# A change to a kernel

A Trainium2 kernel in raw Bass. Each change is traced through the code before it is run; then its result is given, and at the end why.

## The inputs

From the reference program:

~~~python
kernel_name = 'mk_hybrid_d1_jaxref_r4_7b71c8'
~~~

The reference program's inputs, by name, type and shape:

~~~text
L0_attn_a_x: float32 [8, 512, 256]
L0_attn_a_qkv_w: float32 [768, 256]
L0_attn_a_qkv_b: float32 [768]
L0_attn_a_out_w: float32 [256, 256]
L0_attn_a_out_b: float32 [256]
L0_attn_b_Wq: float32 [256, 256]
L0_attn_b_Wk: float32 [256, 256]
L0_attn_b_Wv: float32 [256, 256]
L0_attn_b_Wo: float32 [256, 256]
L0_ffn_Wq: float32 [256, 256]
L0_ffn_routers: float32 [255, 256]
L0_ffn_leaf_keys: float32 [256, 256]
L0_ffn_leaf_values: float32 [256, 256]
L0_ffn_Wout_w: float32 [256, 256]
L0_ffn_Wout_b: float32 [256]
~~~

## The kernel

This version passes the check below. Parts that the changes do not touch are left out, as marked.

~~~python
from contextlib import ExitStack
import numpy as np
import concourse.bass as bass
from concourse import mybir
F32 = mybir.dt.float32
BF16 = mybir.dt.bfloat16
ALU = mybir.AluOpType
ACT = mybir.ActivationFunctionType
AX_X = mybir.AxisListType.X
P = 128
BATCH, T, D = 8, 512, 256
HEADS = 16
DH = D // HEADS
PAIRS = DH // 2
TILES = T // P
KC = D // P
LEVELS = 8
LEAVES = 2 ** LEVELS
NODES = LEAVES - 1
EPS = 1e-5
THETA = 10000.0
SCALE = float(DH) ** -0.5
MASKED = -1e30
DMA = 16
GROUP = 4
GROUPS = HEADS // GROUP
COLS = 32
BLOCKS = P // COLS
VALUE = DH + 1
QUERY_PARTS = (0, 0, 0, 1, 1, 2)
KEY_PARTS = (0, 1, 2, 0, 1, 0)
SPLITS = len(QUERY_PARTS)
SPLIT_ROWS = SPLITS * DH
SHIFT_ROW = SPLIT_ROWS
STACK_ROWS = SPLIT_ROWS + 1
STEPS = GROUPS * TILES
SLOTS = STEPS * GROUP
GROUP_SLOTS = SLOTS // GROUPS
LEAD = 24
SHIFT_LAG = 2
MIX_LAG = 8
OUT_LAG = MIX_LAG + 1
TURN_LAG = MIX_LAG + 5
RING = 4
SCORE_BANKS = 3
PHASES = 2 * BATCH
AHEAD = 3
FINISH = (
    ("bias_input", 0, (), 1), ("bias_input", 1, (), 3),
    ("turn_attended", 0, (13,), 14), ("turn_attended", 1, (14,), 15),
    ("project_out", 0, (18, 19), 20), ("moments", 0, (), 21),
    ("project_out", 1, (21, 22), 23), ("moments", 1, (), 23), ("spread", 0, (), 24),
    ("normalize", 0, (), 27), ("normalize", 1, (), 28),
    ("turn_normed", 0, (30,), 31), ("turn_normed", 1, (31,), 32),
    ("gates", 0, (35, 37), 38), ("gates", 1, (38, 39), 40),
    ("leaves", 0, (), 42), ("leaves", 1, (), 43), ("leaves", 2, (), 44), ("leaves", 3, (), 45), ("leaves", 4, (), 46),
    ("turn_leaves", 0, (49,), 50), ("turn_leaves", 1, (53,), 54),
    ("mix", 0, (58, 59), 60), ("mix", 1, (61, 62), 63),
)
PREPARE = (
    ("moments", 0, (), 37 - SLOTS), ("moments", 1, (), 38 - SLOTS), ("spread", 0, (), 39 - SLOTS),
    ("normalize", 0, (), 47 - SLOTS), ("normalize", 1, (), 48 - SLOTS),
    ("turn_normed", 0, (50 - SLOTS,), 51 - SLOTS), ("turn_normed", 1, (54 - SLOTS,), 55 - SLOTS),
    ("heads_k", 0, (1, 2), 3), ("heads_k", 1, (3, 5), 6), ("heads_q", 0, (6, 7), 8), ("heads_q", 1, (10, 11), 12),
    ("values", 0, (26, 27), 28), ("values", 1, (43, 45), 46),
)
PREPARE_PLAIN = PREPARE + (
    ("high_k", 0, (), 3), ("rest_k", 0, (), 4), ("middle_k", 0, (), 5), ("low_k", 0, (), 6),
    ("high_k", 1, (), 6), ("rest_k", 1, (), 7), ("middle_k", 1, (), 8), ("low_k", 1, (), 9),
    ("high_q", 0, (), 8), ("rest_q", 0, (), 10), ("middle_q", 0, (), 11), ("low_q", 0, (), 12),
    ("high_q", 1, (), 12), ("rest_q", 1, (), 13), ("middle_q", 1, (), 14), ("low_q", 1, (), 15),
)
PREPARE_CAUSAL = PREPARE + (
    ("products_k", 0, (), 4), ("products_k", 1, (), 4), ("products_k", 2, (), 7), ("products_k", 3, (), 7),
    ("rotate_k", 0, (), 10), ("rotate_k", 1, (), 11), ("high_k", 0, (), 11), ("high_k", 1, (), 12),
    ("products_q", 0, (), 12), ("products_q", 1, (), 12), ("products_q", 2, (), 14), ("products_q", 3, (), 14),
    ("rest_k", 0, (), 12), ("rest_k", 1, (), 13), ("middle_k", 0, (), 13), ("middle_k", 1, (), 14),
    ("low_k", 0, (), 16), ("low_k", 1, (), 16), ("rotate_q", 0, (), 18), ("rotate_q", 1, (), 19),
    ("high_q", 0, (), 19), ("high_q", 1, (), 20), ("rest_q", 0, (), 20), ("rest_q", 1, (), 21),
    ("middle_q", 0, (), 21), ("middle_q", 1, (), 22), ("low_q", 0, (), 22), ("low_q", 1, (), 23),
)
PREPARE_FIRST = (
    ("moments", 0), ("spread", 0), ("normalize", 0), ("moments", 1), ("spread", 1), ("normalize", 1),
    ("turn_normed", 0), ("turn_normed", 1), ("heads_k", 0), ("heads_k", 1), ("high_k", 0), ("heads_q", 0),
    ("high_k", 1), ("heads_q", 1), ("rest_k", 0), ("rest_k", 1), ("middle_k", 0), ("high_q", 0), ("middle_k", 1),
    ("high_q", 1), ("low_k", 0), ("low_k", 1), ("rest_q", 0), ("rest_q", 1), ("middle_q", 0), ("middle_q", 1),
    ("low_q", 0), ("low_q", 1), ("values", 0), ("values", 1),
)
FINISH_LAST = (
    ("turn_attended", 0), ("turn_attended", 1), ("project_out", 0), ("moments", 0), ("spread", 0),
    ("project_out", 1), ("normalize", 0), ("moments", 1), ("spread", 1), ("normalize", 1), ("turn_normed", 0),
    ("gates", 0), ("turn_normed", 1), ("gates", 1),
    ("leaves", 0), ("leaves", 1), ("leaves", 2), ("leaves", 3), ("leaves", 4),
    ("leaves", 5), ("leaves", 6), ("leaves", 7), ("leaves", 8), ("leaves", 9),
    ("turn_leaves", 0), ("mix", 0), ("turn_leaves", 1), ("mix", 1),
)
LEAF_LEVELS = ((0, 1, 2, 3), (4, 5), (6,), (7,), (7,))
BANK_STEPS = ("turn_attended", "project_out", "turn_normed", "gates", "turn_leaves", "mix", "heads_k", "heads_q",
              "values")
PLAIN_DMAS, CAUSAL_DMAS = 2 * SPLITS, 4 * SPLITS
EVENTS = (
    "scores_full", "max_done", "shift_row", "shift_sent0", "shift_sent1", "keyed_full",
    "exp_done", "causal_done", "mixed_done", "out_ready", "out_turned", "inverse_done", "attended",
    "moments_done", "spread_done", "variance", "rstd", "normed", "turned_full", "turned", "added_full",
    "x_ready", "biased", "gates_full", "gates", "level_done", "heads_full", "raw_ready", "product_done",
    "rotated", "high", "rest", "middle", "low", "values_full", "values_ready", "stacked0", "stacked1",
    "x_loaded", "x_again", "moved", "kept", "stored",
)
def causal(n):
    return n >= PHASES - AHEAD or (n >= AHEAD and n % 2 == AHEAD % 2)
def element(n):
    if n >= PHASES - AHEAD:
        return n - PHASES + BATCH
    return n if n < AHEAD else (n - AHEAD) // 2 + (0 if causal(n) else AHEAD)
def alone(n):
    return n < 0 or n >= PHASES
def tiles(i, n):
    return range(2 * i, 2 * i + 2) if alone(n) else range(TILES)
def ready_late(m):
    return m in (1, AHEAD, PHASES - 1)
def work_of(n):
    if n > 0:
        yield from ((slots, slot, step, i, n - 1) for step, i, slots, slot in FINISH)
    for m in range(max(n + 1, 1), min(n + 3, PHASES)):
        for step, i, slots, slot in PREPARE_CAUSAL if causal(m) else PREPARE_PLAIN:
            slots, slot = [(max(at, 0) if ready_late(m) else at) + SLOTS * (m - 1 - n) for at in slots], \
                (max(slot, 0) if ready_late(m) else slot) + SLOTS * (m - 1 - n)
            if 0 <= slot < SLOTS:
                yield slots, slot, step, i, m
def schedule(n):
    due = {}
    for _, slot, step, i, m in sorted(work_of(n), key=lambda w: w[1]):
        due.setdefault(slot, []).append((step, i, m))
    return due
def matmul_schedule(n):
    due = {}
    for slots, _, step, i, m in sorted(work_of(n), key=lambda w: w[1]):
        for part, slot in enumerate(slots):
            due.setdefault(slot, []).append((step, i, m, part))
    return due
def score_unit(n, slot):
    n, unit = n + (slot + LEAD) // SLOTS, (slot + LEAD) % SLOTS
    return n, unit, unit // 16, unit % 16 // TILES, unit % TILES
def score_bank(n, unit):
    return (unit + n % 2) % SCORE_BANKS
def units_since(n, unit):
    before = [(p, u) for p in (n - 1, n) for u in range(SLOTS) if (p, u) < (n, unit)]
    return next(i for i, (p, u) in enumerate(reversed(before)) if score_bank(p, u) == score_bank(n, unit))
def shift_due(n, unit):
    return unit % 16 == SHIFT_LAG and 16 < n * SLOTS + unit < PHASES * SLOTS + 16
def out_due(n, slot):
    if slot % GROUP_SLOTS == (GROUP_SLOTS - GROUP + TURN_LAG) % GROUP_SLOTS and (n > 0 or slot >= TURN_LAG):
        return (slot // GROUP_SLOTS - (1 if TURN_LAG >= GROUP else 0)) % GROUPS
    return None
def work_banks():
    uses = [(step, i, 0, -1) for step, i in PREPARE_FIRST if step in BANK_STEPS]
    for n in range(PHASES + 1):
        for slot in range(-LEAD if n == 0 else 0, SLOTS if n < PHASES else 0):
            if slot >= 0:
                if out_due(n, slot) is not None:
                    uses.append(("turn_out", n, slot))
                uses += [(step, i, m, n) for step, i, m, part in matmul_schedule(n).get(slot, ()) if part == 0]
    uses.append(("turn_out", PHASES, 0))
    uses += [(step, i, PHASES - 1, PHASES) for step, i in FINISH_LAST if step in BANK_STEPS]
    return {use: at % 2 for at, use in enumerate(uses)}
class Count:
    def __init__(self):
        self.n = dict.fromkeys(EVENTS, 0)
        self.last_read = {}
    def add(self, event, times=1):
        self.n[event] += times
    def some(self, event, back=0):
        return self.n[event] > back
    def of(self, event, back=0):
        return self.n[event] - back
    def next(self, event):
        self.add(event)
        return self.of(event)
def build(nc, x, w, out):
    with ExitStack() as ctx:
        def sb(name, shape, dt=F32):
            return ctx.enter_context(nc.sbuf_tensor(name, shape, dt))
        def bank(name, shape):
            return ctx.enter_context(nc.psum_tensor(name, shape, F32))
        def sem(name):
            return ctx.enter_context(nc.semaphore(name))
        weights = {k: sb(k, [P, KC, D]) for k in ("a_q", "a_k", "a_v", "a_o", "b_q", "b_k", "b_v", "b_o")}
        gate_w = sb("gate_w", [P, KC, D])
        leaf_w = sb("leaf_w", [P, KC, D])
        head_bias = {k: sb(k, [P, 2]) for k in ("a_q_bias", "a_k_bias")}
        wide_bias = {k: sb(k, [P, D]) for k in ("a_v_bias", "a_o_bias")}
        cosine = sb("cosine", [P, T])
        sine = sb("sine", [P, T])
        ident = sb("ident", [P, P])
        mask_b = sb("mask_b", [P, T], BF16)
        minus_half = sb("minus_half", [P, TILES])
        x_in = sb("x_in", [P, TILES, D])
        x_again = sb("x_again", [P, TILES, D])
        x_plain = sb("x_plain", [P, TILES, D])
        x_moved = sb("x_moved", [P, TILES, D])
        x_kept = sb("x_kept", [P, TILES, D])
        x_causal = sb("x_causal", [P, TILES, D])
        q_stack = [sb(f"q_stack{s}", [P, HEADS, T], BF16) for s in range(2)]
        k_stack = [sb(f"k_stack{s}", [P, HEADS, T], BF16) for s in range(2)]
        v_flat = [sb(f"v_ones{s}", [P, TILES * HEADS * VALUE + COLS - VALUE]) for s in range(2)]
        def values_of(s):
            return v_flat[s][:, 0:TILES * HEADS * VALUE].rearrange("p (t h d) -> p t h d", t=TILES, h=HEADS)
# ... lines 208 to 216 left out
        inverse = sb("inverse", [P, TILES, GROUP])
        moments = sb("moments", [P, TILES, 6])
        spread = sb("spread", [P, TILES, 2])
        variance = sb("variance", [P, TILES])
        rstd = sb("rstd", [P, TILES])
        def tiles_of(i):
            return scratch[:, i, :].rearrange("p (t n) -> p t n", t=TILES)
        def halves_of(i):
            return scratch[:, i, :].rearrange("p (c n) -> p c n", c=2)
        def staged(i, n):
            room = (x_kept, x_causal)[i // 2][:, 2 * (i % 2):2 * (i % 2) + 2, :].rearrange("p t n -> p (t n)")
            return room[:, 0:KC * n].rearrange("p (k n) -> p k n", k=KC)
        normed_block, tanh_gates, leaf_probs = tiles_of(0), tiles_of(0), [tiles_of(1), tiles_of(2)]
        raw = dict(k=halves_of(0), q=halves_of(3))
        by_cos, by_sin = halves_of(1), halves_of(2)
        normed_heads = tiles_of(4)
        def rest_of(which, m):
            return halves_of(1) if which == "q" and not causal(m) else halves_of(4)
        ps_max = [bank(f"ps_max{i}", [P, T]) for i in range(SCORE_BANKS)]
        ps_key = [bank(f"ps_key{i}", [P, T]) for i in range(2)]
        ps_out = bank("ps_out", [P, T])
        ps_work = [bank(f"ps_work{i}", [P, T]) for i in range(2)]
        bank_of = {use: ps_work[i] for use, i in work_banks().items()}
        def by_tile(bank):
            return bank[:, :].rearrange("p (t n) -> p t n", t=2)
        def by_head(bank):
            return bank[:, :].rearrange("p (q j c) -> p q j c", q=TILES, j=GROUP)
        on = {name: sem(name) for name in EVENTS}
        first_loaded = sem("first_loaded")
        fold_loaded = sem("fold_loaded")
        rest_loaded = sem("rest_loaded")
        zeroed = sem("zeroed")
        constants = sem("constants")
        ones_made = sem("ones_made")
        ones_set = sem("ones_set")
        fold_full = sem("fold_full")
        leaf_sum = sem("leaf_sum")
        folded = sem("folded")
        FIRST = ("a_k", "a_q", "a_v", "a_k_bias", "a_q_bias", "a_v_bias")
        FOLD = ("ffn_q", "routers", "leaf_values", "ffn_o", "ffn_bias")
        REST = ("a_o", "b_q", "b_k", "b_v", "b_o", "a_o_bias", "cosine", "sine")
        block = ctx.enter_context(nc.Block())
        def load_weight(eng, name, loaded):
            by_rows = lambda ap: ap.rearrange("(k p) n -> p k n", p=P)
            if name in weights:
                dst, src = weights[name][:, :, :], by_rows(w[name])
            elif name in head_bias:
                dst, src = head_bias[name][:, :], w[name]
            elif name in wide_bias:
                dst, src = wide_bias[name][:, :], w[name].partition_broadcast(P)
            elif name == "ffn_bias":
                dst, src = attended[:, 0, :], w[name].partition_broadcast(P)
            elif name in ("cosine", "sine"):
                dst, src = (cosine if name == "cosine" else sine)[:, :], w[name]
            else:
                at = FOLD.index(name)
                dst, src = staged(at, w[name].shape[1]), by_rows(w[name])
            eng.dma_start(dst, src).then_inc(loaded, DMA)
        def program(core, steps, opening, closing):
            def phase(n):
                due = schedule(n)
                for slot in range(SLOTS):
                    core(n, slot)
                    for step, i, m in due.get(slot, ()):
                        if step in steps:
                            steps[step](m, i, n, bank_of.get((step, i, m, n)))
            for step, i in PREPARE_FIRST:
                if step in steps:
                    steps[step](0, i, -1, bank_of.get((step, i, 0, -1)))
            opening()
            for n in range(PHASES):
                phase(n)
            closing()
            for step, i in FINISH_LAST:
                if step in steps:
                    steps[step](PHASES - 1, i, PHASES, bank_of.get((step, i, PHASES - 1, PHASES)))
        def stream(m, n):
            if n >= m:
                return x_causal if causal(m) else x_plain
            return x_in if not causal(m) else x_moved if m < PHASES - 1 else x_plain
        def kept(m):
            return x_kept if m < PHASES - 2 else x_moved if m < PHASES - 1 else x_plain
        @block.sync
        def _(sp):
            count = Count()
            def one(tensor, e):
                return tensor[e].rearrange("(t p) d -> p t d", p=P)
            def load_x(m):
                if count.some("normed"):
                    sp.wait_ge(on["normed"], count.of("normed"))
                    sp.nop(nofuse=True)
                sp.dma_start(x_in[:, :, :], one(x, element(m))).then_inc(on["x_loaded"], DMA)
            def load_again(m):
                if count.some("x_ready"):
                    sp.wait_ge(on["x_ready"], count.of("x_ready"))
                    sp.nop(nofuse=True)
                sp.dma_start(x_again[:, :, :], one(x, element(m))).then_inc(on["x_again"], DMA)
            def core(n, slot):
                if slot == 0:
                    if n > 0:
                        count.add("keyed_full", SLOTS)
                    else:
                        load_x(1)
                if slot == 10 and n + 2 < PHASES and not causal(n + 2):
                    load_x(n + 2)
                if slot == 40 and not causal(n):
                    load_again(n)
            def stack(m, which, part):
                dst = (q_stack if which == "q" else k_stack)[m % 2]
                held = on["stacked0"] if m % 2 == 0 else on["stacked1"]
                for r, holds in enumerate(QUERY_PARTS if which == "q" else KEY_PARTS):
                    if holds == part and causal(m):
                        for c in range(2):
                            rows = slice(r + SPLITS * PAIRS * c, r + SPLITS * PAIRS * (c + 1), SPLITS)
                            sp.dma_start(dst[rows, :, :], parts[which][part][:, c, :]).then_inc(held, DMA)
                    elif holds == part:
                        sp.dma_start(dst[r:SPLIT_ROWS:SPLITS, :, :], parts[which][part][:, :, :]).then_inc(held, DMA)
            def stack_high(which):
                def step(m, i, n, bank):
                    count.add("high")
                    if i == 0:
                        return
                    if count.some("keyed_full"):
                        sp.wait_ge(on["keyed_full"], count.of("keyed_full"))
                        sp.nop(nofuse=True)
                    sp.wait_ge(on["high"], count.of("high"))
                    sp.nop(nofuse=True)
                    stack(m, which, 0)
                return step
            def stack_middle(which):
                def step(m, i, n, bank):
                    count.add("middle")
                    if i == 1:
                        sp.wait_ge(on["middle"], count.of("middle"))
                        sp.nop(nofuse=True)
                        stack(m, which, 1)
                return step
            def stack_low(which):
                def step(m, i, n, bank):
                    count.add("low")
                    if i == 1:
                        sp.wait_ge(on["low"], count.of("low"))
                        sp.nop(nofuse=True)
                        stack(m, which, 2)
                return step
            def normalize(m, i, n, bank):
                count.add("normed")
            def move():
                sp.wait_ge(on["x_ready"], count.of("x_ready"))
                sp.nop(nofuse=True)
                sp.wait_ge(on["normed"], count.of("normed"))
                sp.nop(nofuse=True)
                if count.some("kept"):
                    sp.wait_ge(on["kept"], count.of("kept") * DMA)
                    sp.nop(nofuse=True)
                sp.dma_start(x_moved[:, :, :], x_plain[:, :, :]).then_inc(on["moved"], DMA)
                count.add("moved")
            def keep():
                sp.wait_ge(on["x_ready"], count.of("x_ready"))
                sp.nop(nofuse=True)
                sp.wait_ge(on["moved"], count.of("moved") * DMA)
                sp.nop(nofuse=True)
                sp.dma_start(x_kept[:, :, :], x_moved[:, :, :]).then_inc(on["kept"], DMA)
                count.add("kept")
            def project_out(m, i, n, bank):
                count.add("x_ready")
                if i == 1 and causal(m) and n < PHASES - AHEAD:
                    keep()
                    move()
            def mix(m, i, n, bank):
# ... lines 387 to 389 left out
                if i == 1 and m < 2:
                    move()
                if causal(m) and (i == 1 or alone(n)):
                    sp.wait_ge(on["x_ready"], count.of("x_ready"))
                    sp.nop(nofuse=True)
# ... lines 395 to 398 left out
            def opening():
                pass
            def closing():
                pass
# ... lines 403 to 411 left out
            program(core, dict(high_k=stack_high("k"), middle_k=stack_middle("k"),
                                          low_k=stack_low("k"), high_q=stack_high("q"),
                                          middle_q=stack_middle("q"), low_q=stack_low("q"),
                                          normalize=normalize, project_out=project_out, mix=mix),
                    opening, closing)
            sp.wait_ge(on["stored"], count.of("stored") * DMA)
        @block.gpsimd
        def _(pool):
# ... lines 420 to 438 left out
            def send_shift(n, slot):
                n, unit, g, _, _ = score_unit(n, slot)
                if not shift_due(n, unit):
                    return
                n, g = (n, g - 1) if g else (n - 1, GROUPS - 1)
# ... lines 444 to 464 left out
            def add_bias(dst, i, bias):
                two = dst[:, 2 * i:2 * i + 2, :]
                row = wide_bias[bias][:, :].unsqueeze(1).broadcast_to([P, 2, D])
                pool.tensor_tensor(two, two, row, ALU.add).then_inc(on["biased"], 1)
            def bias_input(m, i, n, bank):
                if not causal(m):
                    if i == 0:
                        pool.wait_ge(on["x_again"], count.next("x_again") * DMA)
                        pool.nop(nofuse=True)
                    add_bias(x_again, i, "a_o_bias")
            def spread_step(m, i, n, bank):
                pool.wait_ge(on["variance"], count.next("variance"))
                pool.nop(nofuse=True)
                some = slice(tiles(i, n)[0], tiles(i, n)[-1] + 1)
                pool.tensor_tensor(rstd[:, some], variance[:, some], minus_half[:, some], ALU.pow)\
                    .then_inc(on["rstd"], 1)
            def normalize(m, i, n, bank):
                count.add("normed")
            def products(which):
                def step(m, i, n, bank):
                    if not causal(m):
                        return
                    c = i // 2
# ... lines 488 to 497 left out
            def heads(m, i, n, bank):
                if not causal(m):
                    count.add("raw_ready")
            def rotate(m, i, n, bank):
                if causal(m):
                    count.add("rotated")
            def low_part(which):
                def step(m, i, n, bank):
                    if m == 0 and which == "k" and i == 0:
                        pool.wait_ge(ones_set, 2 * DMA)
                    pool.wait_ge(on["middle"], count.next("middle"))
                    pool.nop(nofuse=True)
                    pool.tensor_tensor(parts[which][2][:, i, :], rest_of(which, m)[:, i, :], parts[which][1][:, i, :],
                                       ALU.subtract).then_inc(on["low"], 1)
                return step
            def opening():
                pool.wait_ge(rest_loaded, DMA * len(REST))
                for slot in range(-LEAD, 0):
                    send_shift(0, slot)
            def closing():
                pass
            program(core, dict(bias_input=bias_input, spread=spread_step, normalize=normalize,
                                            heads_k=heads, heads_q=heads,
                                            products_k=products("k"), products_q=products("q"),
                                            rotate_k=rotate, rotate_q=rotate, low_k=low_part("k"),
                                            low_q=low_part("q")), opening, closing)
        @block.scalar
        def _(act):
            count = Count()
            act.wait_ge(first_loaded, DMA * len(FIRST))
            def core(n, slot):
# ... lines 529 to 538 left out
                ended = (GROUP_SLOTS - GROUP + OUT_LAG) % GROUP_SLOTS
                if slot % GROUP_SLOTS == ended and (n > 0 or slot >= GROUP_SLOTS):
                    copy_out((slot // GROUP_SLOTS - 1) % GROUPS, OUT_LAG // GROUP)
            def copy_out(g, begun):
                act.wait_ge(on["mixed_done"], count.of("mixed_done", begun))
                act.activation(out_raw[g % 2][:, :], ps_out[:, :], ACT.Copy).then_inc(on["out_ready"], 1)
            def opening():
                pass
            def closing():
                copy_out(GROUPS - 1, 0)
            def turn(m, i, n, bank):
                act.wait_ge(on["turned_full"], count.next("turned_full"))
                dst = turned_heads if n < m else turned_block
                act.activation(dst[:, :, 2 * P * i:2 * P * i + 2 * P],
                               bank[:, :].rearrange("p (k n) -> p k n", k=KC), ACT.Copy).then_inc(on["turned"], 1)
            def gates(m, i, n, bank):
                act.wait_ge(on["gates_full"], count.next("gates_full"))
                act.activation(tanh_gates[:, 2 * i:2 * i + 2, 0:NODES], by_tile(bank)[:, :, 0:NODES], ACT.Tanh,
                               scale=0.5).then_inc(on["gates"], 1)
            def heads(which):
                def step(m, i, n, bank):
                    act.wait_ge(on["heads_full"], count.next("heads_full"))
                    dst = raw[which][:, i, :]
                    if causal(m):
                        act.activation(dst, bank[:, :], ACT.Copy).then_inc(on["raw_ready"], 1)
                    else:
                        act.activation(dst, bank[:, :], ACT.Identity,
                                       bias=head_bias[f"a_{which}_bias"][:, i:i + 1]).then_inc(on["raw_ready"], 1)
                    count.add("raw_ready")
                return step
            def high_part(which):
                def step(m, i, n, bank):
                    if causal(m):
                        act.wait_ge(on["rotated"], count.next("rotated"))
                    else:
                        act.wait_ge(on["raw_ready"], count.of("raw_ready"))
                    act.activation(parts[which][0][:, i, :], raw[which][:, i, :], ACT.Copy).then_inc(on["high"], 1)
                return step
            def middle_part(which):
                def step(m, i, n, bank):
                    act.wait_ge(on["rest"], count.next("rest"))
                    act.activation(parts[which][1][:, i, :], rest_of(which, m)[:, i, :], ACT.Copy)\
                       .then_inc(on["middle"], 1)
                return step
            def values(m, i, n, bank):
                count.add("values_full")
                if causal(m):
                    act.wait_ge(on["values_full"], count.of("values_full"))
                    act.activation(values_of(m % 2)[:, 2 * i:2 * i + 2, :, 0:DH],
                                   by_tile(bank).rearrange("p t (h d) -> p t h d", h=HEADS), ACT.Copy)\
                       .then_inc(on["values_ready"], 1)
            program(core, dict(turn_attended=turn, turn_normed=turn, turn_leaves=turn, gates=gates,
                                           heads_k=heads("k"), heads_q=heads("q"), high_k=high_part("k"),
                                           high_q=high_part("q"), middle_k=middle_part("k"),
                                           middle_q=middle_part("q"), values=values), opening, closing)
        @block.vector
        def _(dve):
            count = Count()
            def largest(n, slot):
                n, unit, g, j, qt = score_unit(n, slot)
                if n < PHASES:
                    keys = P * (qt + 1) if causal(n) else T
                    dve.wait_ge(on["scores_full"], count.next("scores_full"))
                    src, dst = ps_max[score_bank(n, unit)][:, 0:keys], neg_max[g % 2][:, TILES * j + qt:TILES * j + qt + 1]
                    if causal(n):
                        dve.tensor_tensor_reduce(out=src, in0=src, in1=mask_b[:, T - keys:], scale=-1.0,
                                                 scalar=-MASKED, op0=ALU.add, op1=ALU.min, accum_out=dst)\
                           .then_inc(on["max_done"], 1)
                    else:
                        dve.tensor_reduce(out=dst, in_=src, axis=AX_X, op=ALU.max, negate=True)\
                           .then_inc(on["max_done"], 1)
                    count.add("max_done")
                if shift_due(n, unit):
                    h = (g + 1) % 2
                    sent = on["shift_sent0"] if h == 0 else on["shift_sent1"]
                    dve.wait_ge(on["max_done"], count.of("max_done", SHIFT_LAG + 1 if n < PHASES else 0))
                    if count.some(f"shift_sent{h}"):
                        dve.wait_ge(sent, count.of(f"shift_sent{h}") * DMA)
                    count.add(f"shift_sent{h}", BLOCKS)
                    dve.transpose(shift_rows[h][:, :], neg_max[h][:, :]).then_inc(on["shift_row"], 1)
            def divide(g, bank):
                turned = by_head(bank)
                if count.some("attended"):
                    dve.wait_ge(on["attended"], count.of("attended"))
                count.add("attended")
                dve.wait_ge(on["out_turned"], count.next("out_turned"))
                dve.reciprocal(inverse[:, :, :], turned[:, :, :, DH]).then_inc(on["inverse_done"], 1)
                dve.wait_ge(on["inverse_done"], count.next("inverse_done"))
                dst = attended[:, :, GROUP * DH * g:GROUP * DH * (g + 1)].rearrange("p q (j d) -> p q j d", j=GROUP)
                dve.tensor_tensor(dst, turned[:, :, :, 0:DH],
                                  inverse[:, :, :].unsqueeze(3).broadcast_to([P, TILES, GROUP, DH]), ALU.mult)\
                   .then_inc(on["attended"], 1)
            def core(n, slot):
                largest(n, slot)
                if out_due(n, slot) is not None:
                    divide(out_due(n, slot), bank_of["turn_out", n, slot])
            def opening():
                dve.wait_ge(constants, 6)
                dve.wait_ge(fold_loaded, DMA * len(FOLD))
                dve.wait_ge(fold_full, 1)
                for c in range(KC):
                    dve.tensor_copy(gate_w[:, c, 0:NODES], ps_max[c][:, 0:NODES]).then_inc(folded, 1)
                    dve.tensor_tensor(leaf_w[:, c, :], ps_key[c][:, 0:D], attended[:, 0, :], ALU.add)\
                       .then_inc(leaf_sum, 1)
                dve.wait_ge(leaf_sum, KC)
                dve.tensor_scalar(leaf_w[:, :, :], leaf_w[:, :, :], 2.0 ** -LEVELS, None, ALU.mult).then_inc(folded, 1)
                for slot in range(-LEAD, 0):
                    largest(0, slot)
            def closing():
                divide(GROUPS - 1, bank_of["turn_out", PHASES, 0])
            def add(m, i, bank, src):
                two = slice(2 * i, 2 * i + 2)
                dst = x_causal if causal(m) else x_plain
                dve.wait_ge(on["added_full"], count.next("added_full"))
                dve.tensor_tensor(dst[:, two, :], by_tile(bank), src[:, two, :], ALU.add).then_inc(on["x_ready"], 1)
                count.add("x_ready")
            def project_out(m, i, n, bank):
                if i == 0 and causal(m):
                    dve.wait_ge(on["kept"], count.of("kept") * DMA)
                    dve.wait_ge(on["stored"], count.next("stored") * DMA)
                elif not causal(m):
                    dve.wait_ge(on["biased"], count.next("biased"))
                    if i == 0 and count.some("moved"):
                        dve.wait_ge(on["moved"], count.of("moved") * DMA)
                add(m, i, bank, kept(m) if causal(m) else x_again)
                if i == 1 and causal(m) and n < PHASES - AHEAD:
                    count.add("kept")
                    count.add("moved")
            def mix(m, i, n, bank):
                add(m, i, bank, stream(m, n))
                if i == 1 and m < 2:
                    count.add("moved")
                    count.add("kept", m)
            def moments_step(m, i, n, bank):
                src = stream(m, n)
                if src is x_in and i == 0:
                    dve.wait_ge(on["x_loaded"], count.next("x_loaded") * DMA)
                elif src is x_moved and i == 0:
                    dve.wait_ge(on["moved"], count.of("moved") * DMA)
                elif n >= m or m == PHASES - 1:
                    dve.wait_ge(on["x_ready"], count.of("x_ready"))
                for t in (2 * i, 2 * i + 1):
                    last = dve.bn_stats(moments[:, t, :], src[:, t, :])
                last.then_inc(on["moments_done"], 1)
                count.add("moments_done")
            def spread_step(m, i, n, bank):
                dve.wait_ge(on["moments_done"], count.of("moments_done"))
                dve.nop(nofuse=True)
                some = tiles(i, n)
                for t in some:
                    last = dve.bn_aggr(spread[:, t, :], moments[:, t, :])
                last.then_inc(on["spread_done"], 1)
                dve.wait_ge(on["spread_done"], count.next("spread_done"))
                some = slice(some[0], some[-1] + 1)
                dve.tensor_scalar(variance[:, some], spread[:, some, 1], EPS, None, ALU.add)\
                   .then_inc(on["variance"], 1)
            def normalize(m, i, n, bank):
                src = stream(m, n)
                if i == 0 or alone(n):
                    dve.wait_ge(on["rstd"], count.next("rstd"))
                if i == 0:
                    if n < m and count.some("low"):
                        dve.wait_ge(on["low"], count.of("low"))
                    elif n >= m and count.some("rest"):
                        dve.wait_ge(on["rest"], count.of("rest"))
                dst = normed_heads if n < m else normed_block
                for t in (2 * i, 2 * i + 1):
                    last = dve.tensor_scalar(dst[:, t, :], src[:, t, :], spread[:, t, 0:1], rstd[:, t:t + 1],
                                             ALU.subtract, ALU.mult)
                last.then_inc(on["normed"], 1)
            def leaves(m, i, n, bank):
                some, i = tiles(i // len(LEAF_LEVELS), n), i % len(LEAF_LEVELS)
                if i == 0:
                    count.add("gates", len(some) // 2)
                    dve.wait_ge(on["gates"], count.of("gates"))
                    dve.wait_ge(on["low"], count.of("low"))
                some = slice(some[0], some[-1] + 1)
                for level in LEAF_LEVELS[i]:
                    nodes = 2 ** level
                    gate = tanh_gates[:, some, nodes - 1:2 * nodes - 1]
                    above = leaf_probs[(level + 1) % 2][:, some, 0:nodes]
                    below = leaf_probs[level % 2][:, some, 0:2 * nodes].rearrange("p t (n s) -> p t n s", s=2)
                    left, right = level < LEVELS - 1 or i == 3, level < LEVELS - 1 or i == 4
                    if level == 0:
                        dve.tensor_scalar(below[:, :, :, 0], gate, -1.0, 1.0, ALU.mult, ALU.add)
                        last = dve.tensor_scalar(below[:, :, :, 1], gate, 1.0, None, ALU.add)
                    else:
                        dve.wait_ge(on["level_done"], count.of("level_done"))
                        if left:
                            last = dve.scalar_tensor_tensor(out=below[:, :, :, 0], in0=gate, scalar=1.0, in1=above,
                                                            op0=ALU.subtract, op1=ALU.mult, reverse0=True)
                        if right:
                            last = dve.scalar_tensor_tensor(out=below[:, :, :, 1], in0=gate, scalar=1.0, in1=above,
                                                            op0=ALU.add, op1=ALU.mult)
                    last.then_inc(on["level_done"], 1)
                    count.add("level_done")
            def rotate(which):
                def step(m, i, n, bank):
                    if not causal(m):
                        return
                    if i == 0:
                        count.add("product_done", 4)
                        dve.wait_ge(on["product_done"], count.of("product_done"))
                        dve.tensor_tensor(raw[which][:, 0, :], by_cos[:, 0, :], by_sin[:, 1, :], ALU.subtract)\
                           .then_inc(on["rotated"], 1)
                    else:
                        dve.tensor_tensor(raw[which][:, 1, :], by_sin[:, 0, :], by_cos[:, 1, :], ALU.add)\
                           .then_inc(on["rotated"], 1)
                return step
            def rest_part(which):
                def step(m, i, n, bank):
                    dve.wait_ge(on["high"], count.next("high"))
                    if which == "q" and causal(m):
                        dve.wait_ge(on["low"], count.of("low"))
                    dve.tensor_tensor(rest_of(which, m)[:, i, :], raw[which][:, i, :], parts[which][0][:, i, :],
                                      ALU.subtract).then_inc(on["rest"], 1)
                    count.add("rest")
                return step
            def low_step(m, i, n, bank):
                count.add("low")
            def values(m, i, n, bank):
                dst = values_of(m % 2)[:, 2 * i:2 * i + 2, :, 0:DH]
                src = by_tile(bank).rearrange("p t (h d) -> p t h d", h=HEADS)
                if m == 0 and i == 0:
                    dve.wait_ge(first_loaded, DMA * len(FIRST))
                count.add("values_full")
                if not causal(m):
                    dve.wait_ge(on["values_full"], count.of("values_full"))
                    bias = wide_bias["a_v_bias"][:, :].rearrange("p (h d) -> p h d", h=HEADS).unsqueeze(1)
                    dve.tensor_tensor(dst, src, bias.broadcast_to([P, 2, HEADS, DH]), ALU.add)\
                       .then_inc(on["values_ready"], 1)
            program(core, dict(project_out=project_out, mix=mix, moments=moments_step, spread=spread_step,
                                           normalize=normalize, leaves=leaves, rotate_k=rotate("k"),
                                           rotate_q=rotate("q"), rest_k=rest_part("k"), rest_q=rest_part("q"),
                                           low_k=low_step, low_q=low_step, values=values),
                    opening, closing)
        @block.tensor
        def _(pe):
            count = Count()
            def take(bank, event):
                if bank.name in count.last_read:
                    read, n = count.last_read[bank.name]
                    pe.wait_ge(on[read], count.of(read, count.n[read] - n))
                count.add(event)
                count.last_read[bank.name] = event, count.n[event]
# ... lines 784 to 799 left out
            def ahead(n, slot):
                n, unit, g, j, qt = score_unit(n, slot)
                if n < PHASES:
                    scores(n, unit, g, j, qt)
            def by_key(n, slot):
# ... lines 805 to 817 left out
            def mixed(n, step, begun):
# ... lines 819 to 830 left out
                for j in range(GROUP):
                    at = VALUE * (HEADS * kb + GROUP * g + j)
                    last = pe.matmul(ps_out[COLS * j:COLS * j + COLS, q0:T], v_flat[n % 2][:, at:at + COLS],
                                     probs[step % RING][:, j, q0:T], start=(kb == 0), stop=(kb == TILES - 1),
                                     tile_position=(0, COLS * j))
                last.then_inc(on["mixed_done"], 1)
            def turn_out(g, begun, bank):
                pe.wait_ge(on["out_ready"], count.of("out_ready", begun))
                take(bank, "attended")
                for qt in range(TILES):
                    last = pe.transpose(bank[:, P * qt:P * qt + P], out_raw[g % 2][:, P * qt:P * qt + P], ident[:, :])
                last.then_inc(on["out_turned"], 1)
            def core(n, slot):
                ahead(n, slot)
                if out_due(n, slot) is not None:
                    turn_out(out_due(n, slot), 1, bank_of["turn_out", n, slot])
                by_key(n, slot)
                if slot % GROUP == MIX_LAG % GROUP:
                    step = (slot - MIX_LAG) // GROUP
                    if step >= 0:
                        mixed(n, step, MIX_LAG - GROUP + 1)
                    elif n > 0:
                        mixed(n - 1, step + STEPS, MIX_LAG - GROUP + 1)
            def opening():
# ... lines 855 to 865 left out
                pe.wait_ge(ones_set, 2 * DMA)
                for slot in range(-LEAD, 0):
                    ahead(0, slot)
            def closing():
                for late in range(MIX_LAG // GROUP):
                    step = STEPS - MIX_LAG // GROUP + late
                    mixed(PHASES - 1, step, SLOTS - GROUP * (step + 1))
                turn_out(GROUPS - 1, 0, bank_of["turn_out", PHASES, 0])
            def turn_tiles(src, i, bank):
                take(bank, "turned")
                for k in range(KC):
                    for t in range(2):
                        last = pe.transpose(by_tile(bank)[:, k, P * t:P * t + P], src[:, 2 * i + t, P * k:P * k + P],
                                            ident[:, :])
                last.then_inc(on["turned_full"], 1)
            def turn_attended(m, i, n, bank, parts):
                pe.wait_ge(on["attended"], count.of("attended"))
                turn_tiles(attended, i, bank)
            def turn_normed(m, i, n, bank, parts):
                pe.wait_ge(on["normed"], count.next("normed"))
                turn_tiles(normed_heads if n < m else normed_block, i, bank)
            def turn_leaves(m, i, n, bank, parts):
                if i == 0 or alone(n):
                    count.add("level_done", LEVELS + 1)
                    pe.wait_ge(on["level_done"], count.of("level_done"))
                turn_tiles(leaf_probs[(LEVELS - 1) % 2], i, bank)
            def rows(turned, weight, i, bank, width, read, parts, full):
                if 0 in parts:
                    pe.wait_ge(on["turned"], count.of("turned"))
                    take(bank, read)
                for t in parts:
                    tile = slice(P * (2 * i + t), P * (2 * i + t + 1))
                    for k in range(KC):
                        last = pe.matmul(by_tile(bank)[:, t, 0:width], turned[:, k, tile], weight[:, k, 0:width],
                                         start=(k == 0), stop=(k == KC - 1))
                if 1 in parts:
                    last.then_inc(on[full], 1)
            def project_out(m, i, n, bank, parts):
                rows(turned_block, weights["b_o" if causal(m) else "a_o"], i, bank, D, "x_ready", parts, "added_full")
            def gates(m, i, n, bank, parts):
                rows(turned_block, gate_w, i, bank, NODES, "gates", parts, "gates_full")
            def mix(m, i, n, bank, parts):
                rows(turned_block, leaf_w, i, bank, D, "x_ready", parts, "added_full")
            def values(m, i, n, bank, parts):
                rows(turned_heads, weights["b_v" if causal(m) else "a_v"], i, bank, D, "values_ready", parts, "values_full")
            def heads(which):
                def step(m, i, n, bank, parts):
                    weight = weights[("b_" if causal(m) else "a_") + which]
                    if 0 in parts:
                        pe.wait_ge(on["turned"], count.of("turned"))
                        take(bank, "raw_ready")
                    for k in parts:
                        last = pe.matmul(bank[:, :], weight[:, k, P * i:P * i + P], turned_heads[:, k, :],
                                         start=(k == 0), stop=(k == KC - 1))
                    if 1 in parts:
                        last.then_inc(on["heads_full"], 1)
                return step
            steps = dict(turn_attended=turn_attended, turn_normed=turn_normed, turn_leaves=turn_leaves,
                         project_out=project_out, gates=gates, mix=mix, values=values,
                         heads_k=heads("k"), heads_q=heads("q"))
            whole = range(2)
            for step, i in PREPARE_FIRST:
                if step in steps:
                    steps[step](0, i, -1, bank_of[step, i, 0, -1], whole)
            opening()
            for n in range(PHASES):
                due = matmul_schedule(n)
                for slot in range(SLOTS):
                    core(n, slot)
                    for step, i, m, part in due.get(slot, ()):
                        steps[step](m, i, n, bank_of[step, i, m, n], (part,))
            closing()
            for step, i in FINISH_LAST:
                if step in steps:
                    steps[step](PHASES - 1, i, PHASES, bank_of[step, i, PHASES - 1, PHASES], whole)
def by_pairs(weight):
    inner = weight.shape[1:]
    return np.moveaxis(weight.reshape((HEADS, PAIRS, 2) + inner), (0, 1, 2), (2, 1, 0)).reshape((D,) + inner)
def by_dims(weight):
    inner = weight.shape[1:]
    return np.moveaxis(weight.reshape((HEADS // 2, 2, DH) + inner), (0, 1, 2), (2, 0, 1)).reshape((D,) + inner)
def rope_tables():
    rates = np.float32(THETA) ** (-(np.float32(2.0) * np.arange(PAIRS, dtype=np.float32)) / np.float32(DH))
    angles = np.repeat(rates.astype(np.float32), HEADS)[:, None] * np.arange(T, dtype=np.float32)[None, :]
    return np.cos(angles).astype(np.float32), np.sin(angles).astype(np.float32)
def kernel(**inputs):
# ... lines 952 to 967 left out
    w = {n[3:]: nc.dram_tensor(n, v.shape, F32, kind="ExternalInput").ap() for n, v in arrays.items()}
    out = nc.dram_tensor("out", (BATCH, T, D), F32, kind="ExternalOutput").ap()
# ... lines 970 to 972 left out
~~~

## The check

Each version is built for the chip and then run in the instruction-level simulator with its race detector on. The run must end, and the outputs must be finite and agree with the reference within bounds. A version can fail by a data race, a semaphore race, a deadlock, NaN or inf, wrong values, a read of memory that it has not written, or a refusal by the build. The simulator fills memory that was never written with NaN and refuses most reads of bytes that still belong to an earlier tile.

## Change 1, to the kernel above

~~~diff
--- before.py
+++ after.py
@@ -36,7 +36,7 @@
 STEPS = GROUPS * TILES
 SLOTS = STEPS * GROUP
 GROUP_SLOTS = SLOTS // GROUPS
-LEAD = 24
+LEAD = 28
 SHIFT_LAG = 2
 MIX_LAG = 8
 OUT_LAG = MIX_LAG + 1
@@ -79,6 +79,11 @@
     ("high_q", 0, (), 19), ("high_q", 1, (), 20), ("rest_q", 0, (), 20), ("rest_q", 1, (), 21),
     ("middle_q", 0, (), 21), ("middle_q", 1, (), 22), ("low_q", 0, (), 22), ("low_q", 1, (), 23),
 )
+LATE = {
+    ("moments", 0): ((), 0), ("moments", 1): ((), 1), ("spread", 0): ((), 1), ("normalize", 0): ((), 3),
+    ("normalize", 1): ((), 4), ("turn_normed", 0): ((6,), 7), ("turn_normed", 1): ((7,), 8),
+}
+LATE_BY = 9
 PREPARE_FIRST = (
     ("moments", 0), ("spread", 0), ("normalize", 0), ("moments", 1), ("spread", 1), ("normalize", 1),
     ("turn_normed", 0), ("turn_normed", 1), ("heads_k", 0), ("heads_k", 1), ("high_k", 0), ("heads_q", 0),
@@ -118,15 +123,22 @@
     return range(2 * i, 2 * i + 2) if alone(n) else range(TILES)
 def ready_late(m):
     return m in (1, AHEAD, PHASES - 1)
+def prepare_work(m):
+    for step, i, slots, slot in PREPARE_CAUSAL if causal(m) else PREPARE_PLAIN:
+        if not ready_late(m):
+            yield slots, slot, step, i
+        elif slot < 0:
+            slots, slot = LATE[step, i]
+            yield slots, slot, step, i
+        else:
+            yield tuple(at + LATE_BY for at in slots), slot + LATE_BY, step, i
 def work_of(n):
     if n > 0:
         yield from ((slots, slot, step, i, n - 1) for step, i, slots, slot in FINISH)
     for m in range(max(n + 1, 1), min(n + 3, PHASES)):
-        for step, i, slots, slot in PREPARE_CAUSAL if causal(m) else PREPARE_PLAIN:
-            slots, slot = [(max(at, 0) if ready_late(m) else at) + SLOTS * (m - 1 - n) for at in slots], \
-                (max(slot, 0) if ready_late(m) else slot) + SLOTS * (m - 1 - n)
-            if 0 <= slot < SLOTS:
-                yield slots, slot, step, i, m
+        for slots, slot, step, i in prepare_work(m):
+            if 0 <= slot + SLOTS * (m - 1 - n) < SLOTS:
+                yield tuple(at % SLOTS for at in slots), slot % SLOTS, step, i, m
 def schedule(n):
     due = {}
     for _, slot, step, i, m in sorted(work_of(n), key=lambda w: w[1]):
@@ -293,7 +305,7 @@
         def stream(m, n):
             if n >= m:
                 return x_causal if causal(m) else x_plain
-            return x_in if not causal(m) else x_moved if m < PHASES - 1 else x_plain
+            return x_in if not causal(m) else x_plain if ready_late(m) else x_moved
         def kept(m):
             return x_kept if m < PHASES - 2 else x_moved if m < PHASES - 1 else x_plain
         @block.sync
@@ -675,7 +687,7 @@
                     dve.wait_ge(on["x_loaded"], count.next("x_loaded") * DMA)
                 elif src is x_moved and i == 0:
                     dve.wait_ge(on["moved"], count.of("moved") * DMA)
-                elif n >= m or m == PHASES - 1:
+                elif n >= m or src is x_plain:
                     dve.wait_ge(on["x_ready"], count.of("x_ready"))
                 for t in (2 * i, 2 * i + 1):
                     last = dve.bn_stats(moments[:, t, :], src[:, t, :])
~~~

### Trace

1. Hunks in order.
 - `LEAD = 28` alters `score_unit`, the opening loops `range(-LEAD, 0)`, and the lead over `ps_max`, `neg_max` and the stacks.
 - `LATE` and `LATE_BY = 9` are new tables of slots.
 - `prepare_work` and `work_of` place the preparation of m in (1, 3, 15). They touch `schedule`, `matmul_schedule` and, through `work_banks`, which `ps_work` bank each step gets.
 - `stream`: m = 3 now reads `x_plain` instead of `x_moved`.
 - `moments_step`: `src is x_plain` takes the `x_ready` wait.

2. Phase facts. PHASES = 16 and AHEAD = 3, so phases 0, 1, 2 and the even ones from 4 to 12 are plain. Phases 3, 5, ..., 11, 13, 14, 15 are causal. Late phases are prepared in n = 0 (m = 1), n = 2 (m = 3) and n = 14 (m = 15). `LATE` has a key for every negative-slot entry of `PREPARE`: moments 0/1, spread 0, normalize 0/1, turn_normed 0/1. No KeyError arises. For regular m, `at % SLOTS` turns 50 - 64 into 50 in phase m-2, and the guard on `slot` selects the right phase. No entry has a slot and its parts on opposite sides of zero, so the modulo agrees with the old arithmetic.

3. Is `x_plain` right for m = 3? `element(3)` = 0. Mix of m = 0 ends in phase 1 at slot 63, and `add` writes `x_plain` there. Moments of m = 3 come in phase 2 at slots 0 and 1 after `dve.wait_ge(on["x_ready"], count.of("x_ready"))`. Normalize reads at slots 3 and 4. The next writer of `x_plain` is project_out of m = 1 at slot 20, behind a wait on `added_full`, whose matmuls follow turn_normed's wait on `normed`. Sync's `move()` only reads `x_plain`, and project_out waits on `moved`. The data are element 0. For m = 15 the source was already `x_plain`; mix of m = 12 (element 7) filled it in phase 13. m = 1 still takes `x_in`, because `not causal(m)` is tested first.

4. Does `load_x` overwrite `x_in` too early? For n = 0, `load_x(2)` comes at slot 10 and waits on `normed`. The sync count by then includes m = 1's normalize steps at slots 3 and 4. For n = 2, `load_x(4)` at slot 10 follows m = 3's normalize. The wait covers the readers.

5. Scratch regions in phase 2. Region 0 holds `raw["k"]` and `normed_block`: rest_k runs at slots 21 and 22, before the finishing normalize at slot 27, which waits on `rest`. Regions 1 and 2 hold `by_cos`/`by_sin`: rotate_q reads at 27 and 28, and leaves write at 42 after a wait on `low`. Region 4: normalize at 3 waits on `low`; rest_q at 29 waits on `low` after low_k at 25. These uses remain ordered.

6. LEAD = 28. The first scores of phase m fall in phase m-1 at slot 36. Late low_q steps are by 32, regular ones by 23, so the stacking steps still precede the scores in program order. In the opening, units 0 to 27 contain one `shift_due` unit (18), as with 24. The body of `scores` and the send of shifts are left out, so their waits are not judged.

7. Work banks in phase 2 (m = 3 preparing, m = 1 finishing). Matmul slots after the change:
 - turn_normed: 6 and 7.
 - turn_out: slot 9 (`out_due`: (16 - 4 + 13) % 16 = 9).
 - heads_k 0: (10, 11), sort slot 12.
 - heads_k 1: (3, 5) + 9 = (12, 14), sort slot 15.
 - turn_attended 0: (13,), sort slot 14.
 - turn_attended 1: (14,), sort slot 15.
 - heads_q 0: (15, 16), heads_q 1: (19, 20).
 `work_banks` appends a use only for `part == 0` and alternates `at % 2`. The consecutive uses are heads_k 1 (slot 12), turn_attended 0 (slot 13), turn_attended 1 (slot 14). Nothing else starts between them: the next turn_out is at slot 25 and m = 4's early steps start at 50. With bank A for heads_k 1, the next two get B and then A. Thus turn_attended 1 gets the bank of heads_k 1.

8. Is heads_k 1 closed before turn_attended 1 takes bank A? Its second part is at slot 14, the same slot. `matmul_schedule` sorts on `w[1]`; both keys are 15. `work_of(2)` yields FINISH first and `sorted` is stable. The slot-14 list is therefore [turn_attended 1 part 0, heads_k 1 part 1]. The Tensor program issues turn_attended 1 first.

9. What does turn_attended 1 wait for? `turn_tiles` begins with `take(bank, "turned")`. Bank A's `last_read` was set at slot 12 by `take(bank, "raw_ready")` in heads_k 1, with `count.n["raw_ready"]` = R, that step's own number. `pe.wait_ge(on[read], count.of(read, count.n[read] - n))` becomes a wait for `raw_ready` >= R. No other heads step has taken a count since.

10. Who brings `raw_ready` to R? Only ACT's `heads` increments it, once per heads step, and for heads_k 1 it first does `act.wait_ge(on["heads_full"], count.next("heads_full"))`. That `heads_full` comes from the Tensor engine under `if 1 in parts: last.then_inc(on["heads_full"], 1)`, which is heads_k 1 part 1, behind the blocked wait. ACT's schedule at slot 15 even puts turn_attended 1 before heads_k 1, so it waits on `turned_full` first, also behind the same block. No other path raises either count. The cycle closes on every timing.

11. Did the unshifted slots have this overlap? heads_k 1 stood at (3, 5), with only slot 4 between and no finishing matmul before 13. The shift by 9 created it. In n = 0 there is no FINISH work, so m = 1 passes cleanly. In n = 14 the same slots recur for m = 15.

12. Other split steps: values 0 at (35, 36) and gates 0 at (35, 37) start on different banks, and gates 1 starts at 38, after both close. values 1 at (52, 54) has turn_leaves 1 at 53 on the other bank. turn_normed 1 of m = 4 at 54 sorts with key 55 after values 1 part 1, since m = 3 is yielded before m = 4. Those pairs are ordered.

13. Weighing: stream, x_in, scratch and table keys hold on the printed lines. The bank overlap in phase 2 at slot 14 leaves the Tensor engine waiting for a read of a result whose second half it has not issued. The wait prevents any bank overwrite, so the forecast is a hang rather than wrong values or a race.

Verdict before the run: it deadlocks (chance of passing: 3 in 100).

### Result

The version deadlocked.

~~~text
DeadlockException: Deadlock detected!
simulate(): machine quiescent with 31 timeline(s) still parked — deadlock:
  core 0 I-10332: parked on SemWait { wait: SyncWait { sync_type: semaphore, id: 127, ant_name: Some("raw_ready"), wait_mode: sem_ge_imm, wait_value: Some(14), wait_reg: None }, receive_overhead_ns: 29 }
  core 0 I-170: parked on SemWait { wait: SyncWait { sync_type: semaphore, id: 130, ant_name: Some("high"), wait_mode: sem_ge_imm, wait_value: Some(14), wait_reg: None }, receive_overhead_ns: 0 }
  core 0 I-2479: parked on SemWait { wait: SyncWait { sync_type: semaphore, id: 105, ant_name: Some("keyed_full"), wait_mode: sem_ge_imm, wait_value: Some(144), wait_reg: None }, receive_overhead_ns: 8 }
[cut]
~~~

## Trying a fix

Steps 7 to 10 found it: I-10332's `raw_ready` 14 is R, heads_k 1 of m = 3; I-170's `high` 14 lies downstream; the rest is cut. heads_k 1 must close before turn_attended 1; `LATE_BY = 8` also mends phase 14, while 10 pushes values 1 past turn_normed 1.

~~~diff
--- before.py
+++ after.py
@@ -84,5 +84,5 @@
     ("normalize", 1): ((), 4), ("turn_normed", 0): ((6,), 7), ("turn_normed", 1): ((7,), 8),
 }
-LATE_BY = 9
+LATE_BY = 8
 PREPARE_FIRST = (
     ("moments", 0), ("spread", 0), ("normalize", 0), ("moments", 1), ("spread", 1), ("normalize", 1),
~~~

heads_k 1 now takes (11, 13) and closes at slot 13, before turn_attended 1 reuses its bank at 14. heads_k 0 at 9 still follows turn_normed 1 at 7. values 1 at (51, 53) straddles only turn_leaves 1, on the other bank, and finishes before turn_normed 1 of m = 4 at 54. Bank order holds on the printed lines; the remaining risk is `LEAD = 28` against the left-out waits of `scores`, `by_key` and the shifts. Chance of passing: 85 in 100.

The patched version deadlocked.

~~~text
DeadlockException: Deadlock detected!
simulate(): machine quiescent with 15 timeline(s) still parked — deadlock:
  Core 0: ACT waits for PE, PE waits for ACT.
  Core 0: ACT is stuck at I-2481 (Activation, kernel.py:549): keyed_full (Sem105) is 143 and must be >= 144. PE I-10343 (Matmult, kernel.py:828) would add 1, but comes 3 instructions after I-10338, where PE is stuck; 880 more instructions would add t
~~~

### A second try, on top of the first

The first fault is gone, but the patch fell short: shifting everything by 8 made another cycle. ACT waits for `keyed_full` 144, phase 2's slot 15 (2 * 64 + 16), and PE stops shortly before supplying it; the cut message hides PE's wait. heads_q 0 now starts at slot 14, behind turn_attended 1, and `pe.wait_ge(on["turned"], count.of("turned"))` counts that step's turn. ACT makes it at slot 15, after its core, likely after the exp that needs 144. `LATE_BY = 8` set this off. heads_q 0 must start no earlier than 15, yet stay at ACT slot 16 for m = 1's high_q 0. Returning to 9 would hang turn_normed 1 of m = 4 at 54 on values 1's read at 55, so heads_q 0 alone moves.

~~~diff
--- before.py
+++ after.py
@@ -83,4 +83,5 @@
     ("moments", 0): ((), 0), ("moments", 1): ((), 1), ("spread", 0): ((), 1), ("normalize", 0): ((), 3),
     ("normalize", 1): ((), 4), ("turn_normed", 0): ((6,), 7), ("turn_normed", 1): ((7,), 8),
+    ("heads_q", 0): ((15, 15), 16),
 }
 LATE_BY = 8
@@ -128,5 +129,5 @@
         if not ready_late(m):
             yield slots, slot, step, i
-        elif slot < 0:
+        elif (step, i) in LATE:
             slots, slot = LATE[step, i]
             yield slots, slot, step, i
~~~

At slot 15 PE issues its core, hence `keyed_full` 144, before heads_q 0 waits for the turn that ACT makes at slot 15. Both parts then run together, and ACT reads at 16 as before. The bank order is unchanged, and the other late matmuls wait only for reads placed at their own slot or earlier, values 1 at 54 included. What remains is the left-out waits under `LEAD = 28`, and a race in later phases that the hang has hidden. Chance of passing: 82 in 100.

The patched version passed the check.

The pass confirms that phases 2 and 14 get through with `LEAD = 28` kept; the patched version was not run on a chip. The patch cures both cycles; the Tensor engine gives up the gap between heads_q 0's parts, in m = 1 too. The "would hang" for values 1 is likely, resting on ACT's left-out core.

## Why change 1 failed

Two rules of the code decide it. A bank's next user, on the same in-order program, must come after the last part of its previous user. And a Tensor part may wait only for steps that other engines reach without Tensor work issued after that wait: `phase` runs `core(n, slot)` before the steps of that slot, and ACT's core likely waits for that slot's `keyed_full`.

In the original kernel no finishing matmul lay between the parts `(3, 5)` of heads_k 1, and heads_q 0 at `(6, 7)` came well before turn_attended 1 at 14, so neither wait was for a read that needs later Tensor work. In change 1 itself heads_q 0, at `(15, 16)`, still started after the core of slot 15; its cycle came with `LATE_BY = 8`.

Both waits are circular on any timing, so a chip would hang too (not run); the Trainium skill's page "Debugging Trainium Hangs" names unsatisfiable semaphore waits as a cause.

The trace in hindsight. Steps 7 to 10 decided the first hang, and they hold. Step 12 orders values 1 before turn_normed 1 of m = 4 on the Tensor queue, but does not follow `take` to the read of values 1, which ACT makes at slot 55 while the turn stands at 54. A shift has to be checked against where the awaited read runs, too, as the second hang showed. Step 6 left the bodies of `scores` and `send_shift` unjudged; the patched version keeps `LEAD = 28` and the new source of m = 3, so neither trips the check.

To carry over. When a schedule change moves a matmul group issued in parts, list every bank user between its first and last part: with two alternating banks, a second one there reclaims the open bank and waits for a result whose last part is still to be issued. Then check that each wait of a moved part, and each wait for the read of one, is for a step that the other engine can reach without matmuls issued after that wait.
